# A change to a kernel

A Trainium2 kernel in raw Bass. Each change is traced through the code before it is run; then its result is given, and at the end why.

## The inputs

From the reference program:

~~~python
kernel_name = 'mk_lm_tower_d2_tok_ids768_r4_0a9972'
~~~

The reference program's inputs, by name, type and shape:

~~~text
x: int32 [32, 128]
L0_tok_emb_table: float32 [50257, 192]
L0_tok_ln_gamma: float32 [192]
L0_tok_ln_beta: float32 [192]
L0_attn_w_qkv: float32 [192, 576]
L0_attn_b_qkv: float32 [576]
L0_attn_w_proj: float32 [192, 192]
L0_attn_b_proj: float32 [192]
L0_ffn_Wqk: float32 [192, 384]
L0_ffn_bqk: float32 [384]
L0_ffn_Wv: float32 [3, 192, 64]
L0_ffn_bv: float32 [3, 64]
L0_ffn_conv_w: float32 [64, 1, 3]
L0_ffn_conv_b: float32 [64]
L0_ffn_glob: float32 [4, 64]
L0_ffn_pos_bias: float32 [64, 64]
L0_ffn_Wg1: float32 [192, 32]
L0_ffn_bg1: float32 [32]
L0_ffn_Wg2: float32 [32, 3]
L0_ffn_bg2: float32 [3]
L0_ffn_Wp: float32 [192, 192]
L0_ffn_bp: float32 [192]
L1_attn_ln_w: float32 [192]
L1_attn_w_comp: float32 [192, 128]
L1_attn_w_qkv: float32 [128, 576]
L1_attn_w_reso: float32 [128, 48]
L1_attn_qn_w: float32 [16]
L1_attn_kn_w: float32 [16]
L1_attn_w_outgate: float32 [128, 192]
L1_attn_head_decay: float32 [12]
L1_attn_temperature: float32 [1]
L1_attn_w_proj: float32 [192, 192]
L1_attn_memn_w: float32 [192]
L1_attn_ffn_ln_w: float32 [192]
L1_attn_w1: float32 [192, 512]
L1_attn_w2: float32 [192, 512]
L1_attn_w3: float32 [512, 192]
L1_ffn_ln1_g: float32 [192]
L1_ffn_ln1_b: float32 [192]
L1_ffn_in_proj_w: float32 [576, 192]
L1_ffn_in_proj_b: float32 [576]
L1_ffn_out_proj_w: float32 [192, 192]
L1_ffn_out_proj_b: float32 [192]
L1_ffn_ln2_g: float32 [192]
L1_ffn_ln2_b: float32 [192]
L1_ffn_router_w: float32 [8, 192]
L1_ffn_router_b: float32 [8]
L1_ffn_w1: float32 [8, 192, 768]
L1_ffn_b1: float32 [8, 768]
L1_ffn_w2: float32 [8, 768, 192]
L1_ffn_b2: float32 [8, 192]
~~~

## The kernel

This version passes the check below. Parts that the changes do not touch are left out, as marked.

~~~python
from contextlib import ExitStack
import concourse.bass as bass
import numpy as np
from concourse import mybir
F32 = mybir.dt.float32
BF16 = mybir.dt.bfloat16
I32 = mybir.dt.int32
U32 = mybir.dt.uint32
ALU = mybir.AluOpType
ACT = mybir.ActivationFunctionType
X = mybir.AxisListType.X
RMAX = bass.bass_isa.ReduceOp.max
RADD = bass.bass_isa.ReduceOp.add
P = 128
T = 32
D = 192
C = 96
H = 12
DH = 16
G = 4
NG = T // G
# ... lines 22 to 24 left out
E, FF = 8, 768
# ... lines 26 to 32 left out
class Chain:
    def __init__(self, eng, sem):
        self.eng, self.sem, self.k = eng, sem, 0
    def step(self, ins):
        self.k += 1
        ins.then_inc(self.sem, 1)
        self.eng.wait_ge(self.sem, self.k)
    def clear(self):
        self.eng.sem_clear(self.sem)
        self.k = 0
def table(name):
    pos = np.arange(P, dtype=np.float32)
    if name == "identity":
        return np.eye(P, dtype=np.float32)
    if name == "positions":
        div = np.exp(np.arange(0, D, 2, dtype=np.float32) * np.float32(-np.log(10000.0) / D))
        ang = pos[:, None] * div
        pe = np.zeros((P, D), np.float32)
        pe[:, 0::2], pe[:, 1::2] = np.sin(ang), np.cos(ang)
        return pe
    if name == "rotary":
        freq = np.float32(1.0) / np.float32(10000.0) ** (np.arange(0, DH, 2, dtype=np.float32) / np.float32(DH))
        ang = np.outer(pos, freq).astype(np.float32)
        cos, sin = np.cos(ang), np.sin(ang)
        return np.concatenate([cos, cos, -sin, sin], -1).astype(np.float32)
    if name == "causal":
        return np.where(pos[None, :] > pos[:, None], np.float32(MASKED), np.float32(0.0)).astype(np.float32)
    if name == "causal_t":
        return (pos[:, None] <= pos[None, :]).astype(np.float32)
    if name == "count":
        return np.concatenate([np.tile(pos + 1, (P, 1)), (pos + 1)[:, None]], 1).astype(np.float32)
    if name == "select":
        s = np.zeros((P, 3, P), np.float32)
# ... lines 66 to 69 left out
    if name == "rank":
        return np.tile(8.0 - np.arange(E, dtype=np.float32), (P, G)).astype(np.float32)
# ... lines 72 to 74 left out
def tower(nc, a, out):
    with ExitStack() as ctx:
        def sb(name, shape, dt=F32):
            return ctx.enter_context(nc.sbuf_tensor(name, shape, dt))
        def sem(name):
            return ctx.enter_context(nc.semaphore(name))
        bank = [ctx.enter_context(nc.psum_tensor(f"bank{i}", [P, 512], F32)) for i in range(8)]
        resid = sb("resid", [P, T * D])
        R1 = sb("R1", [P, 12288])
        R2 = sb("R2", [P, 9216])
# ... lines 85 to 88 left out
        ident = sb("ident", [P, P])
# ... lines 90 to 93 left out
        mhalf = sb("mhalf", [P, 96])
# ... lines 95 to 101 left out
        def work(n, dt=F32, fresh=False):
# ... lines 103 to 105 left out
            at = used[0]
            used[0] += words
            assert used[0] <= 9984, used[0]
            w = WK[:, at:at + words]
# ... lines 110 to 112 left out
        wp32 = work(2 * D).rearrange("p (c n) -> p c n", c=2)
# ... lines 114 to 130 left out
        s_load = sem("s_load")
        s_ids = sem("s_ids")
        s_rows = sem("s_rows")
        s_wfree = sem("s_wfree")
        s_idx = sem("s_idx")
        s_gather = [sem(f"s_gather{g}") for g in range(3)]
        s_const = sem("s_const")
# ... lines 138 to 145 stand in the diff
            eng.dma_start(dst, src).then_inc(s_load if s is None else s, 16)
# ... lines 147 to 155 left out
        SX, RX, SW, RW, SP_, RP, SQ, RQ, SK, RK, SV, RV, XW, XWQ, XWK, SS, RSS, SA, AV, SO, RO, OW = range(22)
# ... lines 157 to 167 left out
        def vector_embedded(v, ch, g):
            v.wait_ge(s_gather[g % 3], 16 * G * (g // 3 + 1))
            ch.step(nc.vector.scalar_tensor_tensor(
                out=xg[g % 2], in0=rows_of(resid, g), scalar=float(np.float32(np.sqrt(D))),
                in1=pos[:, :].unsqueeze(1).to_broadcast([P, G, D]), op0=ALU.mult, op1=ALU.add))
            group_stats(ch, g % 2, xg[g % 2])
            nc.vector.tensor_scalar(ve2[:, g % 2, :], mv2[:, g % 2, :, 1], 1e-12, None, ALU.add).then_inc(n1_var, 1)
        def vector_normed(v, ch, g):
            h, r4 = g % 2, rows_of(resid, g)
            for i in range(G):
                ins = nc.vector.scalar_tensor_tensor(out=yg[h][:, i, :], in0=xg[h][:, i, :], scalar=mv2[:, h, i, 0:1],
                                                     in1=gam[:, :], op0=ALU.subtract, op1=ALU.mult)
            ch.step(ins)
            v.wait_ge(n1_rstd, g + 1)
            for i in range(G):
                ins = nc.vector.scalar_tensor_tensor(out=r4[:, i, :], in0=yg[h][:, i, :], scalar=rs2[:, h, i:i + 1],
                                                     in1=bet[:, :], op0=ALU.mult, op1=ALU.add)
            ch.step(ins)
            group_stats(ch, 2 + h, r4)
            nc.vector.tensor_scalar(less_mean[:, h, :], mv2[:, 2 + h, :, 0], -1.0, None, ALU.mult)
            nc.vector.tensor_scalar(ve2[:, 2 + h, :], mv2[:, 2 + h, :, 1], 1e-5, None, ALU.add).then_inc(n2_var, 1)
        def vector_topped(v, g):
            v.wait_ge(n2_norm, g + 1)
            return nc.vector.tensor_reduce(amax[:, g:g + 1], rows_of(R3, g), mybir.AxisListType.XY, ALU.max,
# ... lines 192 to 199 left out
        pt = work(NG * 16 * 32, BF16)
        ptT = [work(N, BF16) for _ in range(2)]
# ... lines 202 to 208 stand in the diff
        sum_all = sb("sum_all", [P, T * H])
        rsum_all = sb("rsum_all", [P, T * H])
        aug_all = sb("aug_all", [P, T * H])
        a_xq, a_xTp, a_xT, a_qkp, a_qk, a_top, a_vp, a_v = [sem(n) for n in (
            "a_xq", "a_xTp", "a_xT", "a_qkp", "a_qk", "a_top", "a_vp", "a_v")]
        b_sc, b_p, b_taken, b_qk, b_vq, b_sp, b_neg, b_bias, b_exp, b_resid = [sem(n) for n in (
            "b_sc", "b_p", "b_taken", "b_qk", "b_vq", "b_sp", "b_neg", "b_bias", "b_exp", "b_resid")]
        c_c, c_ln, c_pt, c_ptTp, c_ptT, c_sp, c_e, c_p, c_op, c_o = [sem(n) for n in (
            "c_c", "c_ln", "c_pt", "c_ptTp", "c_ptT", "c_sp", "c_e", "c_p", "c_op", "c_o")]
        e_oq, e_oTp, e_oT, e_pp, e_h = [sem(n) for n in ("e_oq", "e_oTp", "e_oT", "e_pp", "e_h")]
        s_att = sem("s_att")
# ... lines 220 to 223 left out
        def units(x, g, u):
# ... lines 225 to 233 stand in the diff
            absmax = dict(apply_absolute_value=True)
            XY = mybir.AxisListType.XY
            ch.step(nc.vector.memset(amx[:, :], 0.0))
# ... lines 237 to 246 stand in the diff
                ch.step(nc.vector.tensor_scalar(dst[0:C], wtmp[0:C, :, 0:w], MAGIC, None, ALU.subtract))
        AHEAD = 10
        def vector_attn(v, ch):
# ... lines 250 to 256 stand in the diff
            ch.clear()
# ... lines 258 to 264 left out
            def turn_a(g):
                if g + 1 < NG:
                    quantise(g + 1)
                for o in range(6):
                    v.wait_ge(a_qk, 6 * g + o + 1)
                    nc.vector.tensor_reduce(amax[:, g + 8 + 8 * o:g + 9 + 8 * o], tq[:, o, :], X, ALU.max,
                                            **absmax).then_inc(a_top, 1)
                for b in range(2):
                    v.wait_ge(a_vp, 2 * g + b + 1)
                    nc.vector.scalar_tensor_tensor(
                        out=tiles(tv[:, 2 * b * D:2 * (b + 1) * D]), in0=pair_of_tiles(6 + b), scalar=col(XW),
                        in1=bvb[:, :].unsqueeze(1).to_broadcast([P, 2, D]), op0=ALU.mult, op1=ALU.add).then_inc(a_v, 1)
                v.wait_ge(a_v, 2 * g + 2)
                ch.step(nc.vector.tensor_reduce(amax[:, g + 56:g + 57], tv, X, ALU.max, **absmax))
# ... lines 279 to 281 left out
            ch.clear()
# ... lines 283 to 289 stand in the diff
            ch.step(nc.vector.scalar_tensor_tensor(out=col(SS), in0=col(SQ), scalar=DH ** -0.5, in1=col(SK),
                                                   op0=ALU.mult, op1=ALU.mult))
            ch.step(nc.vector.reciprocal(col(RSS), col(SS)))
            ch.step(nc.vector.tensor_scalar(bqs[:, 0:3], bqk[:, 0:3], col(RQ), None, ALU.mult))
            ch.step(nc.vector.tensor_scalar(bqs[:, 3:6], bqk[:, 3:6], col(RK), None, ALU.mult))
            nc.vector.memset(sum_all[:, :], 0.0).then_inc(b_sc, 1)
            ch.clear()
            def part(r):
                n, k = r // 8, r % 8
                v.wait_ge(b_p, r + 1)
                if k < 2:
                    nc.vector.scalar_tensor_tensor(
                        out=tiles(tv[:, 2 * k * D:2 * (k + 1) * D]), in0=pair_of_tiles(4 + k), scalar=col(XW),
                        in1=bvb[:, :].unsqueeze(1).to_broadcast([P, 2, D]), op0=ALU.mult, op1=ALU.add).then_inc(b_taken, 1)
# ... lines 304 to 313 left out
                                        bqs[:, k - 2:k - 1], ALU.mult, ALU.add).then_inc(b_taken, 1)
# ... lines 315 to 320 stand in the diff
                    nc.vector.tensor_reduce(
                        units(neg_all, g, u), bank[u % 4][:, 0:384].rearrange("p (k n) -> p k n", k=3), X, ALU.max,
# ... lines 323 to 337 stand in the diff
            ch.step(nc.vector.tensor_tensor(col(AV), col(SA), col(SV), ALU.mult))
            nc.vector.tensor_scalar(rsum_all[:, :], rsum_all[:, :], amx[:, 1:2], None, ALU.mult).then_inc(c_c, 1)
            v.wait_ge(c_ln, 1)
            ch.step(nc.vector.scalar_tensor_tensor(out=aug_all[:, :], in0=sum_all[:, :], scalar=col(RSS),
                                                   in1=neg_all[:, :], op0=ALU.mult, op1=ALU.add))
            terms = pt.rearrange("p (u s) -> p u s", s=32)[:, :, 0:9].rearrange("p u (k e) -> p u k e", e=3)
            aug, rest, rest2 = [x.rearrange("p (u k) -> p u k", k=3) for x in (aug_all[:, :], tv[:, 0:384], tv[:, 384:768])]
            v.wait_ge(b_resid, 2 * NG + 1)
# ... lines 346 to 350 left out
            def out_of(t):
                v.wait_ge(c_op, t + 1)
                ps = bank[4 + t % 2][:, 0:D]
                nc.vector.tensor_reduce(amax[:, t:t + 1], ps, X, ALU.max, **absmax)
# ... lines 355 to 364 left out
            out_of(T - 1)
# ... lines 366 to 372 stand in the diff
            ch.clear()
            def quantise_out(g):
                if g >= 2:
                    v.wait_ge(e_oTp, g - 1)
                if g:
                    v.wait_ge(e_oq, g)
                ch.step(nc.vector.tensor_scalar(fx, rows_of(R3, g), col(RO), MAGIC, ALU.mult, ALU.add))
                nc.vector.tensor_scalar(xq[g % 2], fx, MAGIC, None, ALU.subtract).then_inc(e_oq, 1)
# ... lines 381 to 392 left out
            v.wait_ge(e_h, 2 * NG)
# ... lines 394 to 421 stand in the diff
                    for i in range(G):
# ... lines 423 to 463 left out
                    features(k - 2, 4 + k % 4, n).then_inc(b_p, 1)
# ... lines 465 to 470 stand in the diff
                pe.wait_ge(b_qk, 6 * (g + 1))
                for u in range(16):
                    i, j = u // 4, u % 4
                    if 16 * g + u >= 4:
                        pe.wait_ge(b_exp, 16 * g + u - 3)
# ... lines 476 to 478 left out
                                              qk[32 * j:32 * j + 32, 3 + k, i * P:(i + 1) * P], start=True, stop=True)
# ... lines 480 to 485 stand in the diff
                else:
                    pe.wait_ge(c_ptT, n)
                for i in range(G):
                    mm = nc.tensor.transpose(bank7b[:, i * P:(i + 1) * P], pt[:, (n * G + i) * P:(n * G + i + 1) * P],
# ... lines 490 to 520 left out
            for t in range(T):
                scores(t)
                if t % G == 1 and t // G + 1 < NG:
                    turn_terms(t // G + 1)
# ... lines 525 to 530 stand in the diff
                    pe.wait_ge(e_oT, g - 1)
                turn_rows(turned[g % 2], xq[g % 2]).then_inc(e_oTp, 1)
# ... lines 533 to 546 left out
        def scalar_attn(act):
# ... lines 548 to 564 left out
            for g in range(NG):
                for u in range(16):
                    act.wait_ge(b_bias, 16 * g + u + 1)
                    for k in range(3):
                        s = bank[u % 4][:, k * P:(k + 1) * P]
                        ins = nc.scalar.activation(s, s, ACT.Exp, bias=nbias[:, u, k:k + 1], scale=col(SS),
                                                   accum_out=units(sum_all, g, u)[:, k:k + 1])
                    ins.then_inc(b_exp, 1)
            act.wait_ge(c_c, 1)
            nc.scalar.activation(sum_all[:, :], rsum_all[:, :], ACT.Ln).then_inc(c_ln, 1)
# ... lines 575 to 596 left out
        def sync_rest(sp):
            sync_late(sp)
        XY = mybir.AxisListType.XY
        class Region:
            def __init__(self, x, at=0):
                self.x, self.at = x, at
            def take(self, n):
                self.at += n
                assert self.at <= self.x.shape[1], self.at
                return self.x[:, self.at - n:self.at]
        def chunks2(x):
            return x.rearrange("p (c n) -> p c n", c=2)
        W = Region(R2)
# ... lines 610 to 618 left out
        l_at = W.at
        l_qkn, l_rot, l_cnt, l_tri = W.take(2 * DH), W.take(2 * DH), W.take(P + 1), W.take(P)
        W = Region(R3)
        mw_qk_flat = W.take(2 * 6 * P)
        mw_qk, mw_v, mw_o = chunks2(mw_qk_flat), chunks2(W.take(2 * D)), chunks2(W.take(2 * D))
        m_rb, m_rank = W.take(E), W.take(G * E)
        mb_v, mb_o, mb_qk = W.take(D), W.take(D), W.take(6)
        m_ln1g, m_ln1b, m_ln2g, m_ln2b, mw_r = W.take(2), W.take(2), W.take(2), W.take(2), chunks2(W.take(2 * E))
        x_ln2g, x_ln2b = W.take(2), W.take(2)
        R3_used = W.at
        WID = D + 2
        zeros = sb("zeros", [P, WID])
# ... lines 631 to 633 left out
        s_wf, s_wm, s_pad = [sem(n) for n in ("s_wf", "s_wm", "s_pad")]
        def load_rows(sp, sm, pairs):
            for dst, src in pairs:
                sp.dma_start(dst, src, allow_slow_non_contiguous=True).then_inc(sm, 16)
# ... lines 638 to 644 left out
        loads_f = [
# ... lines 646 to 660 left out
        loads_l = [
# ... lines 662 to 671 left out
        for dst, name in ((lw_1b, "L1_attn_w1"), (lw_2b, "L1_attn_w2")):
            for n in range(2):
                loads_l.append((dst[HE * n:HE * (n + 1), :].rearrange("p (f n) -> p f n", f=2),
# ... lines 675 to 689 left out
        for o in range(6):
            for j in range(4):
                at = D * (o // 3) + DH * (4 * (o % 3) + j)
                loads_m.append((mb_qk[32 * j:32 * j + DH, o:o + 1], column("L1_ffn_in_proj_b", at, DH)))
# ... lines 694 to 702 stand in the diff
            sync_x(sp)
# ... lines 704 to 711 left out
        def in_turns(eng, first, second, over=lambda: None):
            with eng.Fori(0, NG) as g:
                alternate(*[first(g, a) for a in streams])
                alternate(*[second(g, a) for a in streams])
                over()
        def in_turns_apart(eng, first, second, over=lambda: None):
            p0, p1 = streams
            alternate(first(0, p0))
            over()
            with eng.Fori(0, NG - 1) as g:
                alternate(first(g, p1), second(g, p0))
                alternate(first(g + 1, p0), second(g, p1))
                over()
            alternate(first(NG - 1, p1), second(NG - 1, p0))
            alternate(second(NG - 1, p1))
            over()
        def in_turns_routed(eng, first, second, routed, over=lambda: None):
            p0, p1 = streams
            alternate(first(0, p0, False))
            over()
            alternate(first(0, p1, False), second(0, p0, False))
            alternate(first(1, p0, True), second(0, p1, False))
            over()
            with eng.Fori(1, NG - 1) as g:
                alternate(first(g, p1, True), second(g, p0, True))
                alternate(first(g + 1, p0, True), second(g, p1, True))
                over()
            alternate(first(NG - 1, p1, True), second(NG - 1, p0, True))
# ... lines 740 to 747 left out
        s_loop = sem("s_loop")
        regions = [Region(WK), Region(R1)]
        def take(n, t=None):
            r = regions[0] if regions[0].at + n <= 9984 else regions[1]
            x = r.take(n)
            return x if t is None else x.rearrange("p (t d) -> p t d", t=t)
        for n, a in enumerate(streams):
            a.n, a.bank = n, bank[4 * n:4 * n + 4]
            a.sems = [sem(f"pair{n}_{i}") for i in range(34)]
# ... lines 757 to 759 left out
        begin = [r.at for r in regions]
        def loop_memory():
            for r, at in zip(regions, begin):
                r.at = at
        def tiles_of(g, a):
            return tiles(resid[:, bass.ds((g * 2 + a.n) * (M * D), M * D)])
        def turn(a, src, b, ready):
            for c in range(2):
                for i in range(M):
                    mm = nc.tensor.transpose(a.bank[b][0:C, c * NM + i * P:c * NM + (i + 1) * P],
                                             src[:, i, c * C:(c + 1) * C], ident[:, :])
# ... lines 771 to 780 left out
        def turn_doubled(a, src, b, ready):
            for i in range(M):
                w = slice(NM + i * P, NM + (i + 1) * P)
                nc.tensor.transpose(a.bank[b][:, i * P:(i + 1) * P], src[:, i, 0:P], ident[:, :])
                for n in range(2):
                    mm = nc.tensor.matmul(a.bank[b][HE * n:HE * (n + 1), w], src[:, i, P:D], ident[:, :], start=True, stop=True)
# ... lines 787 to 801 left out
        def wide(x, n=M):
            return x.unsqueeze(1).to_broadcast([P, n, D])
# ... lines 804 to 813 left out
        def normalised(v, a, f, src, dst, at):
            v.wait_ge(f.root, at)
# ... lines 816 to 823 left out
        def mean_squares(v, a, f, at):
            v.wait_ge(f.squared, at)
            nc.vector.tensor_scalar(a.ve[:, 0:M], a.mv[:, :, 0], 1.0 / D, 1e-6, ALU.mult, ALU.add).then_inc(f.var, 1)
        def roots(pool, a, f, at, n=M):
            pool.wait_ge(f.var, at)
            nc.gpsimd.tensor_tensor(a.rs[:, 0:n], a.ve[:, 0:n], mhalf[:, 0:n], ALU.pow).then_inc(f.root, 1)
        def chain_over(ch):
            ch.step(nc.vector.memset(amx[:, :], 0.0))
            ch.clear()
        def loop_ends(v):
# ... lines 834 to 836 left out
            nc.vector.memset(amx[:, :], 0.0).then_inc(s_loop, 1)
        loop_memory()
        for a in streams:
# ... lines 840 to 843 left out
            a.pt = take(M * 384).rearrange("p (b e n) -> p b e n", b=M, e=3)
# ... lines 845 to 848 left out
        def f_signals(a):
            s = Own()
            s.var, s.root, s.x, s.xTp, s.xT, s.qk_p, s.qk, s.v_p, s.v, s.gate_in, \
                s.gate_exp, s.conv, s.scores, s.rowmax, s.exp, s.scaled, s.turned_p, s.turned, s.y_p, s.y, \
# ... lines 853 to 859 stand in the diff
        def over_e(x):
            return x.unsqueeze(2).to_broadcast([P, M, TE])
        def vector_f_1(v, ch, g, a, f):
# ... lines 863 to 875 left out
            nc.vector.tensor_tensor(a.vv, a.bank[2][:, 0:M * VG].rearrange("p (t n) -> p t n", t=M),
                                    fb_vg.unsqueeze(1).to_broadcast([P, M, VG]), ALU.add).then_inc(f.v, 1)
            v.wait_ge(f.v, per(g, 1, 1))
            ch.step(nc.vector.tensor_scalar(a.vv[:, :, D:VG], a.vv[:, :, D:VG], 0.0, None, ALU.max))
            for i in range(M):
                ins = nc.vector.tensor_tensor(a.gp[:, i], a.vv[:, i, D:VG].unsqueeze(1).to_broadcast([P, TE, GH]),
                                              fw_g2.rearrange("p (n e) -> p e n", e=TE), ALU.mult)
            ch.step(ins)
            ch.step(nc.vector.tensor_reduce(a.gt, a.gp, X, ALU.add))
            ch.step(nc.vector.tensor_tensor(a.gt, a.gt, fb_g2.unsqueeze(1).to_broadcast([P, M, TE]), ALU.add))
            ch.step(nc.vector.tensor_reduce(a.m4, a.gt, X, ALU.max))
            nc.vector.tensor_tensor(a.gt, a.gt, over_e(a.m4), ALU.subtract).then_inc(f.gate_in, 1)
        def vector_f_2(v, ch, g, a, f):
            for i in range(M):
                v.wait_ge(f.scores, per(g, M, i + 1))
                for b, at in (((0, slice(0, 3, 2)), (1, slice(1, 2))), ((2, slice(0, 1)), (3, slice(1, 3))))[i]:
                    n = 2 if at in (slice(0, 3, 2), slice(1, 3)) else 1
                    ins = nc.vector.scalar_tensor_tensor(
                        out=a.s[:, i, at, :], in0=a.bank[b][:, 0:n * P].rearrange("p (e n) -> p e n", e=n),
                        scalar=HE ** -0.5, in1=f_mask.unsqueeze(1).to_broadcast([P, n, P]), op0=ALU.mult, op1=ALU.add)
                ch.step(ins)
                nc.vector.tensor_reduce(a.nm[:, i, :], a.s[:, i], X, ALU.max, negate=True).then_inc(f.rowmax, 1)
# ... lines 898 to 900 left out
            ch.step(nc.vector.tensor_reduce(a.m4, a.ge, X, ALU.add))
            ch.step(nc.vector.reciprocal(a.m4, a.m4))
# ... lines 903 to 914 left out
            ch.step(nc.vector.tensor_reduce(a.m4, a.we, X, ALU.add))
            ch.step(nc.vector.reciprocal(a.m4, a.m4))
            ch.step(nc.vector.tensor_tensor(a.we, a.we, over_e(a.m4), ALU.mult))
            for i in range(M):
                v.wait_ge(f.exp, per(g, M, i + 1))
                ch.step(nc.vector.reciprocal(a.rsum[:, i, :], a.rsum[:, i, :]))
# ... lines 921 to 969 left out
        def tensor_f_2(pe, g, a, f):
            for i in range(M):
                pe.wait_ge(f.scaled, per(g, M, i + 1))
                for e in range(TE):
                    mm = nc.tensor.transpose(a.bank[2 * i][:, e * P:(e + 1) * P], a.s[:, i, e, :], ident[:, :])
                mm.then_inc(f.turned_p, 1)
            for i in range(M):
                pe.wait_ge(f.turned, per(g, M, i + 1))
                b = a.bank[2 * i + 1]
                for e in range(2):
                    nc.tensor.matmul(b[HE * e:HE * (e + 1), 0:P], a.vv[:, i, e * HE:(e + 1) * HE], a.pt[:, i, e, :], start=True,
                                     stop=True)
                nc.tensor.matmul(b[HE * i:HE * (i + 1), P:2 * P], a.vv[:, i, 2 * HE:D], a.pt[:, i, 2, :], start=True,
# ... lines 983 to 1008 left out
        def scalar_f_2(act, g, a, f):
# ... lines 1010 to 1019 left out
            for i in range(M):
                act.wait_ge(f.turned_p, per(g, M, i + 1))
                nc.scalar.activation(a.pt[:, i], a.bank[2 * i][:, 0:384].rearrange("p (e n) -> p e n", e=TE),
                                     ACT.Copy).then_inc(f.turned, 1)
            for i in range(M):
                act.wait_ge(f.y_p, per(g, M, i + 1))
                half = slice(HE * i, HE * (i + 1))
# ... lines 1027 to 1037 stand in the diff
            vector_f(v, ch)
            vector_l(v, ch)
            vector_m(v, ch)
            vector_x(v, ch)
        def pool_rest(pool):
# ... lines 1043 to 1052 left out
                            lambda g, a, prev: pool_m_2(pool, g, a, m_signals(a), prev),
                            lambda g, a: pool_routed(pool, g, a, m_signals(a)))
# ... lines 1055 to 1061 stand in the diff
            nc.tensor.transpose(bank[0][:, 0:P], ident[:, :], ident[:, :])
            in_turns_apart(pe, lambda g, a: tensor_l_1(pe, g, a, l_signals(a)),
                           lambda g, a: tensor_l_2(pe, g, a, l_signals(a)))
            pe.wait_ge(s_wm, 16 * len(loads_m))
            pe.wait_ge(s_loop, 4)
            nc.tensor.transpose(bank[0][:, 0:P], ident[:, :], ident[:, :])
            in_turns_routed(pe, lambda g, a, prev: tensor_m_1(pe, g, a, m_signals(a), prev),
                            lambda g, a, prev: tensor_m_2(pe, g, a, m_signals(a), prev),
                            lambda g, a: tensor_routed(pe, g, a, m_signals(a)))
# ... lines 1071 to 1077 stand in the diff
            scalar_l_setup(act)
            in_turns_apart(act, lambda g, a: scalar_l_1(act, g, a, l_signals(a)),
# ... lines 1080 to 1082 left out
            nc.scalar.activation(still[:, 4:5], mhalf[:, 0:1], ACT.Copy)
# ... lines 1084 to 1110 left out
        l_s0, l_s1 = sem("l_s0"), sem("l_s1")
# ... lines 1112 to 1116 left out
                s.gate_s, s.slots_v = a.sems[0:34]
            return s
        def heads(x):
            return x.rearrange("p (h d) -> p h d", d=DH)
        def vector_l(v, ch):
            ch.step(nc.vector.tensor_scalar(l_qkn, l_qkn, ROOT_SCALE, None, ALU.mult))
            for s in range(2):
                w = l_qkn[:, s * DH:(s + 1) * DH]
                nc.vector.tensor_tensor(l_cw[:, s, :], l_rot[:, 0:DH], w, ALU.mult)
# ... lines 1126 to 1135 left out
            ch.step(nc.vector.reciprocal(l_ld, l_ld))
# ... lines 1137 to 1143 left out
            ch.step(nc.vector.reciprocal(l_w, l_w))
# ... lines 1145 to 1184 left out
        def vector_l_1(v, ch, g, a, f):
# ... lines 1186 to 1189 left out
            for i in range(M):
                v.wait_ge(f.cat, per(g, M, i + 1))
                ve = a.ve[:, 24 * i:24 * i + 24]
                ch.step(nc.vector.tensor_reduce(ve, heads(a.a[:, 384 * i:384 * i + 384]), X, ALU.add))
# ... lines 1194 to 1199 left out
            for s in range(2):
                q4, a4, b4 = [x[:, :, s] for x in v4]
                bc = lambda w: w.unsqueeze(1).unsqueeze(1).to_broadcast([P, M, H, w.shape[1]])
# ... lines 1203 to 1211 left out
            for i in range(M):
                w = slice(384 * i, 384 * i + 384)
                ch.step(nc.vector.tensor_tensor(heads(a.a[:, w]), heads(a.qk[:, w]),
                                                a.rs[:, 24 * i:24 * i + 24].unsqueeze(2).to_broadcast([P, 24, DH]), ALU.mult))
# ... lines 1216 to 1237 left out
            nc.vector.tensor_tensor(a.va[:, :, :, 0:DH], a.r.rearrange("p t (h d) -> p t h d", d=DH),
                                    a.z.unsqueeze(3).to_broadcast([P, M, H, DH]), ALU.mult).then_inc(f.value, 1)
# ... lines 1240 to 1304 left out
        def turned_back(pe, g, a, f, i):
            pe.wait_ge(f.oT, per(g, M, i + 1))
            for k in range(3):
                mm = nc.tensor.transpose(a.bank[2 + i][:, k * P:(k + 1) * P], a.ts[:, i, k, :], ident[:, :])
# ... lines 1309 to 1319 left out
        def tensor_l_1(pe, g, a, f):
# ... lines 1321 to 1335 left out
            for i in range(M):
                pe.wait_ge(f.pads, per(g, M, i + 1))
                for k in range(6):
                    mm = nc.tensor.transpose(a.bank[2 * i + k // 3][:, (k % 3) * P:(k % 3 + 1) * P],
                                             a.pad[:, i, 4 * k:4 * k + 4, :].rearrange("p h s -> p (h s)"), ident[:, :])
# ... lines 1341 to 1351 left out
        def tensor_l_2(pe, g, a, f):
# ... lines 1353 to 1362 left out
            for i in range(M):
                if i:
                    yield
                for c in range(4):
                    mm = nc.tensor.matmul(a.bank[0][:, i * D:(i + 1) * D], a.hid[:, c, i * P:(i + 1) * P], lw_3[:, c, :],
                                          start=(c == 0), stop=(c == 3))
            mm.then_inc(f.ffn_p, 1)
        def scalar_l_setup(act):
            nc.scalar.activation(l_ld, l_hd, ACT.Exp, scale=-1.0).then_inc(l_s1, 1)
            act.wait_ge(l_s0, 1)
            nc.scalar.activation(l_w, l_ld, ACT.Ln)
            nc.scalar.activation(l_hd, l_ld, ACT.Ln).then_inc(l_s1, 1)
# ... lines 1375 to 1379 left out
        def scalar_l_1(act, g, a, f):
# ... lines 1381 to 1399 left out
            nc.scalar.activation(a.z2, a.z, ACT.Sin, scale=float(np.pi / 4)).then_inc(f.gate_s, 1)
# ... lines 1401 to 1443 left out
        W = Region(R2)
# ... lines 1445 to 1451 left out
        assert W.at <= l_at
# ... lines 1453 to 1458 left out
        def vector_m(v, ch):
# ... lines 1460 to 1473 left out
            nc.vector.memset(amx[:, :], 0.0).then_inc(s_loop, 1)
# ... lines 1475 to 1524 left out
        def vector_m_2(v, ch, g, a, f, prev):
            for i in range(M):
# ... lines 1527 to 1529 left out
                nc.vector.tensor_tensor(heads(a.m_ao[:, i, :]), ps[:, :, 0:DH],
                                        a.m_den[:, i, :].unsqueeze(2).to_broadcast([P, H, DH]), ALU.mult).then_inc(f.out, 1)
# ... lines 1532 to 1564 left out
        def placed(v, ch, g, a, f):
# ... lines 1566 to 1573 left out
            nc.vector.tensor_tensor(a.r_dest, a.bank[0][:, 384:384 + M * E].rearrange("p (t e) -> p t e", t=M),
                                    r_base.unsqueeze(1).to_broadcast([P, M, E]), ALU.add).then_inc(f.r_pos, 1)
# ... lines 1576 to 1688 left out
        def positions(pe, g, a, f):
            pe.wait_ge(f.r_sel, per(g, 2, -1))
            at = a.bank[0][:, 384:384 + M * E]
            nc.tensor.matmul(at, l_tri, a.r_sel.rearrange("p t e -> p (t e)"), start=True, stop=False)
            nc.tensor.matmul(at, r_ones, a.r_run.rearrange("p t e -> p (t e)"), start=False, stop=True).then_inc(f.r_pos_p, 1)
# ... lines 1694 to 1745 left out
        W = Region(R1)
# ... lines 1747 to 1750 left out
        W = Region(R3[:, R3_used:])
# ... lines 1752 to 1762 left out
        x_sel_r, x_pos_p, x_read, x_dup, x_turned, x_xT, x_up, x_gelu, x_dn, x_out, x_add, x_end_st, s_zero = [
            sem("x_" + n) for n in ("sel", "pos_p", "read", "dup", "turned", "xT", "up", "gelu", "dn", "out", "add", "end_st",
                                    "zero")]
        x_w, x_x = [[sem(f"x_{n}{b}") for b in range(B3)] for n in ("w", "x")]
        x_sc = [sem(f"x_sc{b}") for b in range(2)]
        def vector_x(v, ch):
            nc.vector.memset(amx[:, :], 0.0).then_inc(x_sel_r, 1)
# ... lines 1770 to 1792 left out
            nc.vector.memset(amx[:, :], 0.0).then_inc(x_out, 1)
# ... lines 1794 to 1837 left out
        def sync_x(sp):
            def load_weights(g, h):
# ... lines 1840 to 1843 left out
                for dst, src in ((xw_1a[h], w1[:, 0:P, :].rearrange("a p n -> p (a n)")),
# ... lines 1845 to 1849 left out
                    sp.dma_start(dst, src, allow_slow_non_contiguous=True).then_inc(x_w[h], 16)
# ... lines 1851 to 1854 left out
            sp.wait_ge(x_read, 1)
            for h in range(B3):
                load_weights(0, h)
                if h == 0:
                    sp.wait_ge(x_sc[0], 80 * NG)
                    sp.wait_ge(x_sc[1], 80 * NG)
                load_rows_of(0, h)
            with sp.Fori(0, TURNS - 1) as g:
                for h in range(B3):
                    sp.wait_ge(x_out, per(g, B3, h + 2))
                    load_weights(g + 1, h)
                    load_rows_of(g + 1, h)
            sp.wait_ge(x_add, 32 * NX)
            flat = lambda x: x.rearrange("r d -> (r d)").rearrange("(p n) -> p n", p=P)
            sp.dma_start(flat(out.rearrange("t p d -> (t p) d")), flat(acc[0:T * P, :])).then_inc(x_end_st, 16)
            sp.wait_ge(x_end_st, 16)
        def tensor_x(pe):
# ... lines 1872 to 1909 left out
            def group_of(g, h, more, first=False):
                up(g, h, 0, first)
# ... lines 1912 to 1951 left out
        def _(sp):
            load(sp, idl[:, :], AP["x"], s_ids)
            load(sp, ident[:, :], AP["identity"])
            load(sp, pos[:, :], AP["positions"], s_rows)
            load(sp, gam[:, :], rows("L0_tok_ln_gamma"), s_rows)
            load(sp, bet[:, :], rows("L0_tok_ln_beta"), s_rows)
            load(sp, bprojb[:, :], rows("L0_attn_b_proj"))
            load(sp, bvb[:, :], AP["L0_attn_b_qkv"][2 * D:3 * D].partition_broadcast(P))
            load(sp, wv32[0:C], halves("L0_attn_w_qkv")[:, :, 2 * D:3 * D])
            load(sp, wp32[0:C], halves("L0_attn_w_proj"))
            sp.wait_ge(s_wfree, 1)
            for c in range(2):
                for qk in range(2):
                    dst = wq32[0:C, c, 384 * qk:384 * qk + 384].rearrange("p (h s) -> p h s", s=32)[:, :, 0:DH]
                    src = AP["L0_attn_w_qkv"][C * c:C * c + C, D * qk:D * qk + D].rearrange("p (h s) -> p h s", s=DH)
                    load(sp, dst, src)
            for o in range(6):
                for j in range(4):
                    at = D * (o // 3) + DH * (4 * (o % 3) + j)
                    load(sp, bqk[32 * j:32 * j + DH, o:o + 1],
                         AP["L0_attn_b_qkv"][at:at + DH].rearrange("(n a) -> n a", a=1))
            load(sp, wtmp[:, 0, 0:3 * P], AP["select"])
            sync_rest(sp)
        @block.vector
        def _(v):
# ... lines 1977 to 1979 left out
            nc.vector.memset(mhalf[:, :], -0.5).then_inc(s_const, 1)
# ... lines 1981 to 1988 left out
            for k in range(NG + 2):
                if k < NG:
                    vector_embedded(v, ch, k)
                if k == 2:
                    v.wait_ge(s_load, 16 * n_first)
# ... lines 1994 to 2009 stand in the diff
                                        in_=AP["L0_tok_emb_table"],
# ... lines 2011 to 2015 left out
            for k in range(NG + 1):
                if k < NG - 2:
                    gather((k + 2) * G)
                    gather((k + 2) * G + 1)
# ... lines 2020 to 2028 stand in the diff
                if k >= 1:
                    g, h = k - 1, (k - 1) % 2
                    pool.wait_ge(n2_var, g + 1)
                    nc.gpsimd.tensor_tensor(rs2[:, 2 + h, :], ve2[:, 2 + h, :], mhalf[:, 0:G], ALU.pow).then_inc(n2_rstd, 1)
# ... lines 2033 to 2049 left out
def kernel(**inputs):
# ... lines 2051 to 2054 left out
    for name, given in inputs.items():
        x = np.asarray(given)
# ... lines 2057 to 2060 left out
        x = np.ascontiguousarray(x)
# ... lines 2062 to 2070 left out
~~~

## The check

Each version is built for the chip and then run in the instruction-level simulator with its race detector on. The run must end, and the outputs must be finite and agree with the reference within bounds. A version can fail by a data race, a semaphore race, a deadlock, NaN or inf, wrong values, a read of memory that it has not written, or a refusal by the build. The simulator fills memory that was never written with NaN and refuses most reads of bytes that still belong to an earlier tile.

## Change 1, to the kernel above

~~~diff
--- before.py
+++ after.py
@@ -138,8 +138,7 @@
         c_v = sem("c_v")
         n1_var, n1_rstd, n2_var, n2_rstd, n2_shift, n2_norm = [sem(n) for n in (
             "n1_var", "n1_rstd", "n2_var", "n2_rstd", "n2_shift", "n2_norm")]
-        s_wmx, s_gwx = sem("s_wmx"), sem("s_gwx")
-        s_amx, s_gmx = sem("s_amx"), sem("s_gmx")
+        s_amx, s_turned, s_wide, s_gmx = [sem(n) for n in ("s_amx", "s_turned", "s_wide", "s_gmx")]
         s_wqz = sem("s_wqz")
         first_loads = []
         def load(eng, dst, src, s=None):
@@ -202,7 +201,9 @@
         ex = WK[:, 0:4 * 384].rearrange("p (b n) -> p b n", b=4)
         pq = tq[:, :, :].rearrange("p a n -> p (a n)").bitcast(BF16).rearrange("p (b n) -> p b n", b=16)
         amx = sb("amx", [P, 4])
-        gmx = sb("gmx", [P, 4])
+        gmx = bank[0][:, P:P + 4]
+        tops = sb("tops", [4, 1])
+        tops_wide = sb("tops_wide", [4, P])
         bqs = sb("bqs", [P, 6])
         nbias = sb("nbias", [P, 16, 3])
         neg_all = sb("neg_all", [P, T * H])
@@ -225,9 +226,20 @@
             return x[:, 48 * g + 3 * u:48 * g + 3 * u + 3]
         def pair_of_tiles(b):
             return bank[b][:, 0:2 * D].rearrange("p (t d) -> p t d", d=D)
-        def scales(v, ch, at, n, first=0):
+        WEIGHT_TOPS, X_TOP, QKV_TOPS, SUM_TOP, OUT_TOP = 1, 2, 3, 4, 5
+        def vector_tops(v, ch, r, n):
+            v.wait_ge(s_turned, r)
+            ch.step(nc.vector.tensor_reduce(tops[0:n, :], bank[0][0:n, 0:P], X, ALU.max))
+            nc.vector.tensor_copy(tops_wide[0:n, :], tops[0:n, :].to_broadcast([n, P])).then_inc(s_wide, 1)
+            v.wait_ge(s_gmx, r)
+        def tensor_tops(pe, r, at, n):
+            pe.wait_ge(s_amx, r)
+            nc.tensor.transpose(bank[0][0:n, 0:P], amx[:, at:at + n], ident[:, :]).then_inc(s_turned, 1)
+            pe.wait_ge(s_wide, r)
+            nc.tensor.transpose(gmx[:, 0:n], tops_wide[0:n, :], ident[0:n, 0:n]).then_inc(s_gmx, 1)
+        def scales(v, ch, at, n):
             pairs = sc[:, at:at + 2 * n].rearrange("p (n e) -> p n e", e=2)
-            ch.step(nc.vector.tensor_scalar(pairs[:, :, 0], gmx[:, first:first + n], float(np.float32(1) / np.float32(127)), 1e-8,
+            ch.step(nc.vector.tensor_scalar(pairs[:, :, 0], gmx[:, 0:n], float(np.float32(1) / np.float32(127)), 1e-8,
                                             ALU.mult, ALU.max))
             ch.step(nc.vector.reciprocal(pairs[:, :, 1], pairs[:, :, 0]))
         def vector_weight_tops(v, ch):
@@ -237,10 +249,10 @@
             ch.step(nc.vector.tensor_reduce(amx[0:C, 1:2], wq32[0:C], XY, ALU.max, **absmax))
             ch.step(nc.vector.tensor_reduce(amx[0:C, 3:4], wv32[0:C], XY, ALU.max, **absmax))
             ch.step(nc.vector.tensor_tensor(amx[0:C, 1:2], amx[0:C, 1:2], amx[0:C, 3:4], ALU.max))
-            nc.vector.tensor_reduce(amx[0:C, 2:3], wp32[0:C], XY, ALU.max, **absmax).then_inc(s_wmx, 1)
+            nc.vector.tensor_reduce(amx[0:C, 2:3], wp32[0:C], XY, ALU.max, **absmax).then_inc(s_amx, 1)
         def vector_weights(v, ch):
-            v.wait_ge(s_gwx, 1)
-            scales(v, ch, SW, 2, 1)
+            vector_tops(v, ch, WEIGHT_TOPS, 2)
+            scales(v, ch, SW, 2)
             for dst, src, r in ((wq, wq32, RW), (wv, wv32, RW), (wp, wp32, RP)):
                 w = src.shape[2]
                 ch.step(nc.vector.tensor_scalar(wtmp[0:C, :, 0:w], src[0:C], sc[0:C, r:r + 1], MAGIC, ALU.mult, ALU.add))
@@ -250,7 +262,7 @@
             absmax = dict(apply_absolute_value=True)
             XY = mybir.AxisListType.XY
             nc.vector.tensor_reduce(amx[:, 0:1], amax[:, 0:NG], X, ALU.max).then_inc(s_amx, 1)
-            v.wait_ge(s_gmx, 1)
+            vector_tops(v, ch, X_TOP, 1)
             scales(v, ch, SX, 1)
             ch.step(nc.vector.tensor_tensor(col(XW), col(SX), col(SW), ALU.mult))
             nc.vector.memset(nbias[:, :, :], 0.0).then_inc(s_wqz, 1)
@@ -283,7 +295,7 @@
             ch.step(nc.vector.tensor_reduce(amx[:, 0:3:2], amax[:, 8:56].rearrange("p (a n) -> p a n", a=2), X, ALU.max))
             ch.step(nc.vector.tensor_copy(amx[:, 1:2], amx[:, 2:3]))
             nc.vector.tensor_reduce(amx[:, 2:3], amax[:, 56:64], X, ALU.max).then_inc(s_amx, 1)
-            v.wait_ge(s_gmx, 2)
+            vector_tops(v, ch, QKV_TOPS, 3)
             scales(v, ch, SQ, 3)
             ch.step(nc.vector.tensor_tensor(col(XWQ), col(XW), col(RQ), ALU.mult))
             ch.step(nc.vector.tensor_tensor(col(XWK), col(XW), col(RK), ALU.mult))
@@ -315,6 +327,9 @@
                 v.wait_ge(b_taken, r + 1)
                 nc.vector.tensor_scalar(tokens(qk_all, n)[:, k - 2, :], tq[:, k - 2, :], MAGIC, MAGIC, ALU.add,
                                         ALU.subtract).then_inc(b_qk, 1)
+            def reciprocals(g):
+                v.wait_ge(b_exp, 16 * (g + 1))
+                return nc.vector.reciprocal(rsum_all[:, 48 * g:48 * (g + 1)], sum_all[:, 48 * g:48 * (g + 1)])
             def turn_b(g):
                 for u in range(16):
                     v.wait_ge(b_sp, 16 * g + u + 1)
@@ -323,15 +338,17 @@
                         negate=True).then_inc(b_neg, 1)
                     if u % 2 and AHEAD + 8 * g + u // 2 < 8 * NG:
                         part(AHEAD + 8 * g + u // 2)
+                    if g and u == 6:
+                        reciprocals(g - 1)
+                ch.step(nc.vector.memset(amx[:, 3:4], 0.0))
                 ch.clear()
             for r in range(AHEAD):
                 part(r)
             for g in range(NG):
                 turn_b(g)
-            v.wait_ge(b_exp, 16 * NG)
-            ch.step(nc.vector.reciprocal(rsum_all[:, :], sum_all[:, :]))
+            ch.step(reciprocals(NG - 1))
             nc.vector.tensor_reduce(amx[:, 0:1], rsum_all[:, :], X, ALU.max).then_inc(s_amx, 1)
-            v.wait_ge(s_gmx, 3)
+            vector_tops(v, ch, SUM_TOP, 1)
             ch.step(nc.vector.tensor_scalar(col(SA), gmx[:, 0:1], float(np.float32(1) / np.float32(127)), 1e-8,
                                             ALU.mult, ALU.max))
             ch.step(nc.vector.reciprocal(amx[:, 1:2], col(SA)))
@@ -366,7 +383,7 @@
             ch.step(nc.vector.memset(amx[:, 0:1], 0.0))
             ch.step(nc.vector.tensor_reduce(amx[:, 0:1], amax[:, 0:T], X, ALU.max))
             nc.vector.tensor_scalar(amx[:, 0:1], amx[:, 0:1], col(AV), None, ALU.mult).then_inc(s_amx, 1)
-            v.wait_ge(s_gmx, 4)
+            vector_tops(v, ch, OUT_TOP, 1)
             scales(v, ch, SO, 1)
             nc.vector.tensor_tensor(col(OW), col(SO), col(SP_), ALU.mult).then_inc(s_att, 1)
             v.wait_ge(s_att, 1)
@@ -394,28 +411,25 @@
             ch.clear()
             vector_rest(v, ch)
         def pool_attn(pool):
-            def reduce(n, cols):
-                pool.wait_ge(s_amx, n)
-                nc.gpsimd.partition_all_reduce(gmx[:, 0:cols], amx[:, 0:cols], P, RMAX).then_inc(s_gmx, 1)
-            reduce(1, 1)
-            reduce(2, 3)
             def with_bias(g, b):
                 r2 = tiles(resid[:, g * (G * D) + 2 * b * D:g * (G * D) + 2 * (b + 1) * D])
                 nc.gpsimd.tensor_tensor(r2, r2, bprojb[:, :].unsqueeze(1).to_broadcast([P, 2, D]), ALU.add).then_inc(b_resid, 1)
-            nc.gpsimd.memset(pt, 0.0).then_inc(b_resid, 1)
             for g in range(NG):
                 for u in range(16):
                     pool.wait_ge(b_neg, 16 * g + u + 1)
                     nc.gpsimd.tensor_scalar(nbias[:, u, :], units(neg_all, g, u), col(SS), None, ALU.mult).then_inc(b_bias, 1)
                     if u in (7, 15):
                         with_bias(g, u // 8)
-            reduce(3, 1)
-            reduce(4, 1)
+            pool.wait_ge(e_oq, NG)
+            nc.gpsimd.memset(mw_qk_flat, 0.0)
+            nc.gpsimd.memset(mb_qk, 0.0).then_inc(s_pad, 1)
             pool_rest(pool)
         def tensor_attn(pe):
             turned = [bank[b][:, :].bitcast(BF16) for b in (0, 5)]
             bank7b = bank[7][:, :].bitcast(BF16)
             pe.wait_ge(s_const, 3)
+            tensor_tops(pe, WEIGHT_TOPS, 1, 2)
+            tensor_tops(pe, X_TOP, 0, 1)
             pe.wait_ge(s_wqz, 1)
             def turn_rows(b, src):
                 for c in range(2):
@@ -465,6 +479,8 @@
             pe.wait_ge(a_v, 2 * NG)
             pe.wait_ge(a_qk, 6 * NG)
             for r in range(AHEAD):
+                if r == 4:
+                    tensor_tops(pe, QKV_TOPS, 0, 3)
                 part(r)
             for g in range(NG):
                 qk = tokens(qk_all, g)
@@ -480,6 +496,7 @@
                     mm.then_inc(b_sp, 1)
                     if u % 2 == 0 and AHEAD + 8 * g + u // 2 < 8 * NG:
                         part(AHEAD + 8 * g + u // 2)
+            tensor_tops(pe, SUM_TOP, 0, 1)
             def turn_terms(n):
                 if n == 0:
                     pe.wait_ge(c_pt, 1)
@@ -525,6 +542,7 @@
                 if t:
                     times_v(t - 1)
             times_v(T - 1)
+            tensor_tops(pe, OUT_TOP, 0, 1)
             def turn_out(g):
                 pe.wait_ge(e_oq, g + 1)
                 if g >= 2:
@@ -694,9 +712,12 @@
         for j in range(4):
             loads_m.append((mb_qk[32 * j + DH:32 * j + DH + 1, 3:6], AP["count"][0:3, 0:1].rearrange("a b -> b a")))
         def sync_late(sp):
+            sp.wait_ge(c_c, 1)
+            load_rows(sp, s_wf, loads_f)
+            sp.wait_ge(s_wf, 16 * len(loads_f))
             sp.wait_ge(s_att, 1)
-            load_rows(sp, s_wf, loads_f + loads_l)
-            sp.wait_ge(s_pad, 1)
+            load_rows(sp, s_wf, loads_l)
+            sp.wait_ge(s_pad, 2)
             sp.dma_start(xs.rearrange("(p r) d -> p r d", p=P), zeros[:, :].unsqueeze(1).to_broadcast([P, XR // P, WID])
                          ).then_inc(s_zero, 16)
             load_rows(sp, s_wm, loads_m)
@@ -853,7 +874,7 @@
                 s.proj_p = a.sems[0:21]
             return s
         def vector_f(v, ch):
-            v.wait_ge(s_wf, 16 * len(loads_f + loads_l))
+            v.wait_ge(s_wf, 16 * len(loads_f))
             in_turns_apart(v, lambda g, a: vector_f_1(v, ch, g, a, f_signals(a)),
                            lambda g, a: vector_f_2(v, ch, g, a, f_signals(a)), lambda: chain_over(ch))
             loop_ends(v)
@@ -1027,11 +1048,6 @@
                 nc.scalar.activation(a.y[:, i, :], a.bank[2 * i + 1][:, 0:P], ACT.Copy)
                 nc.scalar.activation(a.y[half, 2, :], a.bank[2 * i + 1][half, P:2 * P], ACT.Copy).then_inc(f.y, 1)
         def vector_rest(v, ch):
-            ch.step(nc.vector.memset(zeros[:, :], 0.0))
-            nc.vector.memset(mw_qk_flat, 0.0)
-            ch.step(nc.vector.memset(mb_qk, 0.0))
-            nc.vector.memset(mhalf[:, :], -0.5).then_inc(s_pad, 1)
-            v.wait_ge(s_pad, 1)
             nc.vector.memset(amx[:, :], 0.0).then_inc(s_loop, 1)
             v.wait_ge(s_loop, 1)
             ch.clear()
@@ -1055,7 +1071,7 @@
             pool_x(pool)
         def tensor_rest(pe):
             pe.wait_ge(s_loop, 1)
-            pe.wait_ge(s_wf, 16 * len(loads_f + loads_l))
+            pe.wait_ge(s_wf, 16 * len(loads_f))
             in_turns_apart(pe, lambda g, a: tensor_f_1(pe, g, a, f_signals(a)),
                            lambda g, a: tensor_f_2(pe, g, a, f_signals(a)))
             pe.wait_ge(s_loop, 2)
@@ -1071,7 +1087,7 @@
             tensor_x(pe)
         def scalar_rest(act):
             act.wait_ge(s_loop, 1)
-            act.wait_ge(s_wf, 16 * len(loads_f + loads_l))
+            act.wait_ge(s_wf, 16 * len(loads_f))
             in_turns_apart(act, lambda g, a: scalar_f_1(act, g, a, f_signals(a)),
                            lambda g, a: scalar_f_2(act, g, a, f_signals(a)))
             act.wait_ge(s_loop, 2)
@@ -1994,16 +2010,18 @@
                     nc.vector.tensor_copy(selb[:, :, :], wtmp[:, 0, 0:3 * P].rearrange("p (k n) -> p k n", k=3))
                     nc.vector.tensor_copy(identb[:, :], ident[:, :]).then_inc(s_const, 1)
                     vector_weight_tops(v, ch)
+                if 1 <= k <= NG:
+                    vector_normed(v, ch, k - 1)
                 if k >= 2:
                     ch.step(vector_topped(v, k - 2))
-                if 1 <= k <= NG:
-                    vector_normed(v, ch, k - 1)
-                if k == 4:
+                if k == 2:
                     vector_weights(v, ch)
             ch.clear()
             vector_attn(v, ch)
         @block.gpsimd
         def _(pool):
+            nc.gpsimd.memset(pt, 0.0).then_inc(b_resid, 1)
+            nc.gpsimd.memset(zeros[:, :], 0.0).then_inc(s_pad, 1)
             pool.wait_ge(s_idx, 1)
             def gather(t):
                 pool.indirect_dma_start(out=resid[:, t * D:(t + 1) * D], out_offset=None,
@@ -2020,9 +2038,6 @@
                 if k < NG:
                     pool.wait_ge(n1_var, k + 1)
                     nc.gpsimd.tensor_tensor(rs2[:, k % 2, :], ve2[:, k % 2, :], mhalf[:, 0:G], ALU.pow).then_inc(n1_rstd, 1)
-                if k == 3:
-                    pool.wait_ge(s_wmx, 1)
-                    nc.gpsimd.partition_all_reduce(gmx[:, 1:3], amx[:, 1:3], P, RMAX).then_inc(s_gwx, 1)
                 if k < NG - 2:
                     gather((k + 2) * G + 2)
                     gather((k + 2) * G + 3)
~~~

### Trace

1. Hunks in order.
- Semaphores: `s_wmx`, `s_gwx` go; `s_turned`, `s_wide` come.
- `gmx` becomes `bank[0][:, P:P + 4]`; SBUF `tops` [4,1] and `tops_wide` [4,128] are added.
- `vector_tops`/`tensor_tops` replace the pool reductions, rounds 1 to 5; `scales` loses `first`.
- Weight, X, QKV, sum and out scales call `vector_tops`.
- `reciprocals(g)` splits the `rsum_all` reciprocal by group; a chain step is added to `turn_b`.
- `pool_attn`: reductions go, `pt` memset moves out, memsets of `mw_qk_flat` and `mb_qk` come after `e_oq`.
- `tensor_attn`: five `tensor_tops` calls.
- `sync_late`: `loads_f` after `c_c`, its completion waited, `loads_l` after `s_att`, `s_pad` wait 2.
- `vector_f`, `tensor_rest`, `scalar_rest`: `s_wf` wait drops from `loads_f + loads_l` to `loads_f`.
- `vector_rest`: memsets and `s_pad` wait go, including the `mhalf` one.
- Vector start: weights move from k=4 to k=2, normed before topped. Pool start: `pt` and `zeros` memsets; k=3 reduction goes.

2. Do the five rounds count correctly? `s_amx` increments: weights 1, X 2, QKV 3, sum 4, out 5. PE calls run in the same order. Each round adds one to `s_turned`, `s_wide`, `s_gmx`, and each wait is `r`. The counts close.

3. Are the operands legal? The first transpose takes `amx[:, at:at+n]`, [128,n], with a 128 identity, to [n,128] in PSUM. The second takes `tops_wide[0:n, :]`, [n,128], with `ident[0:n, 0:n]`, to [128,n]. n is 1, 2 or 3. Both are fp32 and start at partition 0. `tops` is written by a `ch.step` before the copy; `tops_wide` is complete at `s_wide`. `amx` partitions 96 to 127 hold zeros from the stepped memset. PSUM is read by VectorE only, which the Trainium skill's PSUM page allows; GpSimd never takes the new `gmx`.

4. Can `gmx` be overwritten before it is read, or bank 0 collide? Round 1: the next PE write needs `s_amx` 2, raised after the stepped `scales`. Round 2: PE next waits `s_wqz` 1, raised after the SX steps. Round 3: scores write bank 0 columns 0:384, but first `pe.wait_ge(b_qk, 6 * (g + 1))`, and `b_qk` is raised in vector parts after the SQ scales. Round 4: `s_amx` 4 follows `b_exp` 128, so bank 0 is drained; the next terms wait `c_pt`. Round 5: `turn_out` waits `e_oq`, after the SO scale. Within a round, the reduce of bank 0 is stepped before `s_wide`, so PE writes after the read. These close.

5. Does the QKV round deadlock? PE runs parts 0 to 3 into banks 4 to 7 (`4 + k % 4`), then round 3, then part 4. The vector raises `s_amx` 3 before it consumes any part, so the first four parts fit without vector help and the fifth comes after. The weight round: PE waits `s_const` 3 and `s_amx` 1, both raised by the vector at k=2, before `vector_weights`. No cycle.

6. Are split reciprocals sound? At g=1, u=6 the wait is `b_exp` 16; those units' `b_neg` were raised in turn 0, so pool and scalar can finish them. A middle trip, g=4, waits 64. The last call waits 128 and is stepped. Slices start at `48 * g` and are 48 wide, the same columns as `units` takes for group g, so the scalar's accumulation into the current group is disjoint. The earlier unstepped reciprocals are followed by the stepped memset of `amx[:, 3:4]`. The chain then clears after its own wait. Closed.

7. Pool moves. `b_resid` still totals 1 + 16 = 17, the vector's `2 * NG + 1`. `s_pad` reaches 1 from `zeros`, 2 from `mb_qk`; SP waits 2. `e_oq` 8 comes after the stepped read of `rows_of(R3, 7)`, so the R3 rows read by quantisation are finished. `mhalf` is already -0.5 from the start memset. Whether `pt` in WK shares words with early buffers depends on left-out lines of `work` (103 to 105, 110 to 130, 192 to 199); no claim is made.

8. `sync_late`, first half. `loads_f` now starts at `c_c`, while phase C still runs. The `loads_f` destinations and the attention's use of R2 are left out, so an overlap cannot be settled. The semaphore is sound: SP waits `16 * len(loads_f)` before issuing any `loads_l`, so a consumer's `loads_f` threshold can be met only by `loads_f`.

9. `sync_late`, second half. Who waits for `loads_l`? Before the change, all three engines waited `16 * len(loads_f + loads_l)` at the start of the f phase, and that also covered the l phase. Now each waits only `16 * len(loads_f)`. Is there a later wait on `s_wf`?
- Vector: `vector_rest` calls `vector_f(v, ch)` then `vector_l(v, ch)`. The first line of `vector_l` is `ch.step(nc.vector.tensor_scalar(l_qkn, l_qkn, ROOT_SCALE, ...))`, with no wait before it.
- Scalar: `act.wait_ge(s_loop, 2)`, then directly `scalar_l_setup(act)`, whose first instruction is the Exp of `l_hd`.
- PE: `pe.wait_ge(s_loop, 2)`, then a transpose and `in_turns_apart(pe, ... tensor_l_1 ...)`. The next load wait is `pe.wait_ge(s_wm, ...)`, after the l phase.

10. Does something order it indirectly? `s_loop` 2 comes from the vector, which has itself waited only for `loads_f`. `s_att` is what releases SP to start `loads_l`; it says nothing of their end. SP goes on to `s_pad`, the `xs` fill and `loads_m`; none of these signals is taken by the vector before `vector_l`, and none follows a wait on `loads_l`. Three lines of `loop_ends` are left out; they are unchanged, and in the old version the full wait had already been made. Sharing the queue would not help either: the Trainium skill's DMA page states that only the full completion count shows data has landed.

11. Which bytes? `loads_l` is printed taking `L1_attn_w1` and `L1_attn_w2` into `lw_1b`, `lw_2b`, weights of the l phase. Whether `l_qkn` itself is in `loads_l` is in left-out lines, but the whole l weight set has lost its wait. Even if the transfers finish long before the f loops end in simulated time, DMA writes and engine reads have no semaphore edge between them. The values would probably be right; the accesses are unordered.

12. Weighing. The tops exchange, reciprocals and counts hold. The missing wait for `loads_l` is present on every schedule, on three engines. The possible overlaps of steps 7 and 8 are unsettled. The forecast is a data race between the `loads_l` DMA writes and the l-phase reads, the remaining doubt being a redundant wait in an unprinted line.

Verdict before the run: it fails with a data race (chance of passing: 15 in 100).

### Result

The version failed with a data race.

~~~text
RaceCondition: Single-core race (core 0)
READ(R2) without proper synchronization with prior op WRITE(R2) that updates s_wf to 592, but this READ only waited on s_wf >= 336. The prior op is SDMA packets on HWDGE queue of SP (qSPDynamicHW) engines 0,1,2,3,4,5,6,7,8,9,10,11,12,13,14,15 (#74 on engine 0).
Prior Instruction I-130 :  SP DMACopy out=[dt.float32@R2_set+6030:[[9216, 128], [1, 16]]] in=[dt.float32@in_L1_attn_qn_w_set:[[0, 128], [1, 16]]] queue=qSPDynamicHW mode=Copy oob_is_err=True cce_op=AluOpType.bypass single_packet=False ant_dge_precooked=True  update:S[s_wf]+=16
Current Instruction I-2764 : DVE TensorScalarPtr out=[dt.float32@R2_set+6030:[[9216, 128], [1, 32]]] in=[dt.float32@R2_set+6030:[[9216, 128], [1, 32]], -0.1875] op0=AluOpType.mult reverse0=False op1=AluOpType.bypass reverse1=False apply_transpose=False is_tensor_scalar_addr=False is_scalar_tensor_tensor=False is_tensor_tensor_scan=False negate_second_output=False  update:S[c_v]++1
~~~

## Trying a fix

Step 9 found this fault: I-2764 is the first read in `vector_l`, of `l_qkn` in R2, and I-130 is its load, raising `s_wf` to 592 against a wait of 336. The repair must restore the full wait on Vector, PE and Scalar before the l phase.

~~~diff
--- before.py
+++ after.py
@@ -878,4 +878,5 @@
             in_turns_apart(v, lambda g, a: vector_f_1(v, ch, g, a, f_signals(a)),
                            lambda g, a: vector_f_2(v, ch, g, a, f_signals(a)), lambda: chain_over(ch))
+            v.wait_ge(s_wf, 16 * len(loads_f + loads_l))
             loop_ends(v)
         def over_e(x):
@@ -1076,4 +1077,5 @@
                            lambda g, a: tensor_f_2(pe, g, a, f_signals(a)))
             pe.wait_ge(s_loop, 2)
+            pe.wait_ge(s_wf, 16 * len(loads_f + loads_l))
             nc.tensor.transpose(bank[0][:, 0:P], ident[:, :], ident[:, :])
             in_turns_apart(pe, lambda g, a: tensor_l_1(pe, g, a, l_signals(a)),
@@ -1092,4 +1094,5 @@
                            lambda g, a: scalar_f_2(act, g, a, f_signals(a)))
             act.wait_ge(s_loop, 2)
+            act.wait_ge(s_wf, 16 * len(loads_f + loads_l))
             scalar_l_setup(act)
             in_turns_apart(act, lambda g, a: scalar_l_1(act, g, a, l_signals(a)),
~~~

The full count is reached only when every load of both lists has landed. The vector takes it before `loop_ends`, so whatever follows `s_loop` 2 is ordered too, and PE and Scalar also wait directly. SP issues `loads_l` after `s_att`, with no dependence on the f loops, so no deadlock arises. The remaining risk is a later fault in the l, m or x phases, likely small, that this race hid. Chance of passing: 87 in 100.

The patched version passed the check.

The run confirms that with the full wait back no race or wrong value is left in the simulator; the patched version was not run on a chip. The patch cures the fault and keeps the early release of the f phase and its overlap with `loads_l`. The vector's wait stands before `loop_ends`, so the PE and Scalar waits after `s_loop` 2 probably add no order. The try's sentence that the full wait must be restored on all three engines is therefore stricter than the fault requires: an engine is also ordered by a signal raised after such a wait. No run tested the hunks apart.

## Why change 1 failed

The deciding rule is on the Trainium skill's DMA page: only the full completion count shows that the data has landed. In the passing kernel the wait for `16 * len(loads_f + loads_l)` before the f phase covered the l-phase reads as well. On a chip the read has no ordering edge either, so a late load could leave it stale bytes and then overwrite the scaled values; how often the long f phase would hide this is not run.

The trace in hindsight. Step 9 decided it, and step 10 ruled out an indirect edge. The result settles step 11's doubt: `l_qkn` is loaded by `loads_l`, since the load of `L1_attn_qn_w` lands at its start. It also answers step 12's reserve about a redundant wait in an unprinted line, for the vector engine; that PE and Scalar lacked one too is likely, but no message shows it. Steps 7 and 8 left open the `pt` memset and the early `loads_f` destinations. The patched version keeps both moves and passes, so the simulator raises nothing there; on a chip they are not run.

To carry over. When one wait for a joint set of DMA loads is narrowed to the first subset, find the first reader of the remaining loads on every engine and check that a wait for the full count stands before it, either on that engine or on another engine whose later signal it waits for.
